# A change to a kernel

A Trainium2 kernel in raw Bass. Each change is traced through the code before it is run; then its result is given, and at the end why.

## The inputs

From the reference program:

~~~python
kernel_name = 'mk_adaln_d1_jaxref_r8_0dc757'
~~~

The reference program's inputs, by name, type and shape:

~~~text
L0_attn_x: float32 [8, 512, 256]
L0_attn_w_in: float32 [1280, 256]
L0_attn_w_out: float32 [256, 256]
L0_ffn_w_gate_up: float32 [2048, 256]
L0_ffn_w_proj: float32 [256, 1024]
L0_c: float32 [8, 256]
L0_wmod: float32 [256, 1536]
~~~

## The kernel

This version passes the check below. Parts that the changes do not touch are left out, as marked.

~~~python
import numpy as np
import concourse.bass as bass
from concourse import mybir
from contextlib import ExitStack
def adaln_attention_ffn_kernel(nc, x, w_in, w_out, w_gate_up, w_proj, c, wmod, gate_rows, out):
    fp32, fp16, bf16, i32 = mybir.dt.float32, mybir.dt.float16, mybir.dt.bfloat16, mybir.dt.int32
    ALU, ACT, AX = mybir.AluOpType, mybir.ActivationFunctionType, mybir.AxisListType
    P = 128
    B, S, D = x.shape
    HID = w_gate_up.shape[0] // 2
    NT = S // P
    NC = D // P
    NM = w_in.shape[0] // P
    NH = HID // P
    HEADS, CHUNK, GROUP = 16, 64, 64
    HD = D // HEADS
# ... lines 17 to 26 left out
    Q, K, V, A, G = range(5)
    ORDER = [2 * kind + h for kind in (A, K, V, G, Q) for h in range(NC)]
    SA, CA, GA, SB, CB, GB = range(6)
    ctx = ExitStack()
    with ctx:
        def sb(name, shape, dt=fp32):
            return ctx.enter_context(nc.sbuf_tensor(name, shape, dt))
        def sem(name):
            return ctx.enter_context(nc.semaphore(name))
        x_all = sb("x_all", [P, B, NT, D])
        ident = sb("ident", [P, P])
        ident16 = sb("ident16", [P, P], bf16)
        ones = sb("ones", [P, P])
# ... lines 40 to 42 left out
        win_hi = sb("win_hi", [P, NC, NM * P], fp16)
        win_lo = sb("win_lo", [P, NC, NM * P], fp16)
        woutT = sb("woutT", [P, NC, D])
        wguT = sb("wguT", [P, NC, 2 * HID], bf16)
        wprojT = sb("wprojT", [P, NH, D], bf16)
# ... lines 48 to 50 left out
        cols_f = sb("cols_f", [P, B, 2 * NC + 3])
        one_col = sb("one_col", [P, 3])
# ... lines 53 to 55 left out
        WU, WP = 2 * HID // P * D, D // P * HID
        WUNIT = 2 * S
        wraw = sb("wraw", [P, WU + WP])
# ... lines 59 to 75 left out
        w_peak = sb("w_peak", [P, 1])
        w_peak1 = sb("w_peak1", [1, 1])
# ... lines 78 to 84 left out
        xn2 = ffn_in[:, 0].rearrange("p (t d) -> p t d", d=D)
        h1 = sb("h1", [P, NC, S])
        h1_hi = sb("h1_hi", [P, NC, S], fp16)
        h1_lo = sb("h1_lo", [P, NC, S], fp16)
        h2 = ffn_in[:, 1].rearrange("p (c s) -> p c s", s=S)
        h2_hi = ffn_in[:, 2, 0:S].bitcast(fp16).rearrange("p (c s) -> p c s", s=S)
        h2_lo = ffn_in[:, 2, S:2 * S].bitcast(fp16).rearrange("p (c s) -> p c s", s=S)
        now_h1 = sb("now_h1", [P, 2 * NC])
        now_p = sb("now_p", [P, NM])
        now_f = sb("now_f", [P, 2 * NC + 3])
        decay = sb("decay", [P, NC, S])
        kv = sb("kv", [P, NC, S])
        v_t = sb("v_t", [P, NC, S])
        query = sb("query", [P, 2, NC * S])
        q_t = query[:, 0].rearrange("p (c s) -> p c s", s=S)
        q_sq = query[:, 1].rearrange("p (c s) -> p c s", s=S)
        gate = sb("gate", [P, NC, S])
# ... lines 102 to 104 left out
        memory = recur[:, 1].rearrange("p (c s) -> p c s", s=S)
        gv = recur[:, 2].rearrange("p (c s) -> p c s", s=S)
        QH = P // HD
# ... lines 108 to 116 left out
        ffn_g = sb("ffn_g", [P, NT, D])
        hidden_all = sb("hidden_all", [P, 2, 6 * S])
        hid_hl = hidden_all[:, :, :].rearrange("p a b -> p (a b)")[:, 0:8 * S].bitcast(fp16).rearrange(
            "p (m t k c) -> p m t k c", m=NH, t=NT, k=2)
        pick = sb("pick", [P, 2, P])
        late = wraw[:, :].rearrange("p (n s) -> p n s", s=S)
# ... lines 123 to 137 stand in the diff
                return wguT[:, k, 4 * n * P:4 * (n + 1) * P]
            first = 4 * (n - 4) + 2 * k
            return wprojT[:, first:first + 2, :].rearrange("p t d -> p (t d)")
        wmod_sb = ffn_in[:, :, :].rearrange("p a b -> p (a b)").rearrange("p (n m) -> p n m", m=6 * D)
# ... lines 142 to 146 left out
        ring = [ctx.enter_context(nc.psum_tensor(f"ring{n}", [P, S], fp32)) for n in range(4)]
        turn = [ctx.enter_context(nc.psum_tensor(f"turn{n}", [P, S], fp32)) for n in range(NC)]
        rows = [ctx.enter_context(nc.psum_tensor(f"rows{n}", [P, S], fp32)) for n in range(2)]
# ... lines 150 to 153 left out
        stored = sem("stored")
        blocks_ok = sem("blocks_ok")
        ident_ok, consts_ok, sel_ok = sem("ident_ok"), sem("consts_ok"), sem("sel_ok")
        c_silu, cT_ps, cT_ok, mod_ps, mod_ok = sem("c_silu"), sem("cT_ps"), sem("cT_ok"), sem("mod_ps"), sem("mod_ok")
        gc_ok = sem("gc_ok")
        gates_stored, gates_in = sem("gates_stored"), [sem("ga_in"), sem("gb_in")]
        peak_ok, peaks_ps, cols_ok = sem("peak_ok"), sem("peaks_ps"), sem("cols_ok")
        row_scales, win_scaled = sem("row_scales"), [sem("win_scaled_v"), sem("win_scaled_s")]
        win_ps, winhi_ok, winlo_ok = sem("win_ps"), sem("winhi_ok"), sem("winlo_ok")
        wout_ps, woutT_ok = sem("wout_ps"), sem("woutT_ok")
        v_setup = sem("v_setup")
        gc_steps = sem("gc_steps")
# ... lines 166 to 172 stand in the diff
        t1_ps, t2_ps = sem("t1_ps"), sem("t2_ps")
        h1_act, h1_ok, h2_act, h2_ok = sem("h1_act"), sem("h1_ok"), sem("h2_act"), sem("h2_ok")
        proj_ps, proj_read = sem("proj_ps"), sem("proj_read")
        nowp_ok, nowh_ok, nowf_ok = sem("nowp_ok"), sem("nowh_ok"), sem("nowf_ok")
        kv_ok, gated_ok = sem("kv_ok"), sem("gated_ok")
        v_at = sem("v_at")
        qsum_ps, qms_ok, seed_ok, newton, qrs_ok, qrs_ps, q_scaled = (
            sem("qsum_ps"), sem("qms_ok"), sem("seed_ok"), sem("newton"), sem("qrs_ok"), sem("qrs_ps"), sem("q_scaled"))
        qwide_ok = sem("qwide_ok")
        y_ok, wo_ps, x1_ok, wga_ok = sem("y_ok"), sem("wo_ps"), sem("x1_ok"), sem("wga_ok")
        gate_ps, up_ps, silu_ok, hid_ok = sem("gate_ps"), sem("up_ps"), sem("silu_ok"), sem("hid_ok")
        hi_ok, lo_ok = sem("hi_ok"), sem("lo_ok")
        h2_last = sem("h2_last")
        gram_ps, hms_ok, hrs_ok = sem("gram_ps"), sem("hms_ok"), sem("hrs_ok")
        down_ps, f_scaled, out_ok, last_out = sem("down_ps"), sem("f_scaled"), sem("out_ok"), sem("last_out")
# ... lines 188 to 200 stand in the diff
            def load_wmod(n):
                sp.dma_start(wmod_sb[:, :, n * S:(n + 1) * S],
                             wmod[:, n * S:(n + 1) * S].rearrange("(n p) m -> p n m", p=P)).then_inc(wmod_in[n], 16)
            sp.dma_start(c_sb[:, :], c).then_inc(c_in, 16)
            sp.dma_start(win[:, :, :], w_in.rearrange("(n p) m -> p n m", p=P)).then_inc(win_in, 16)
# ... lines 206 to 217 left out
            for n in range(2):
                sp.wait_ge(gc_ok, n + 1)
                sp.dma_start(gate_rows[n], gclamp[:, n]).then_inc(gates_stored, 16)
                sp.wait_ge(gates_stored, 16 * (n + 1))
                sp.dma_start(gates[:, n, :, :].rearrange("p b d -> p (b d)"),
                             gate_rows[n].rearrange("b d -> (b d)").partition_broadcast(P)).then_inc(gates_in[n], 16)
            x_rows = out.rearrange("b (n p) m -> b p n m", p=P)
            with sp.Fori(0, B - 1) as b:
# ... lines 226 to 235 stand in the diff
            return x_all[:, bass.ds(b, 1)].rearrange("p b n m -> p (b n) m")
        def row_of(table, b):
            if isinstance(b, int):
                return table[:, b]
            return table[:, bass.ds(b, 1)].rearrange("p b n -> p (b n)")
        def gate_of(b, which):
            if isinstance(b, int):
                return gates[:, which, b:b + 1]
            return gates[:, which, bass.ds(b, 1)]
# ... lines 245 to 333 left out
        def _(act):
# ... lines 335 to 345 left out
            def win_high(j):
                kind = WIN_ORDER[j]
                act.wait_ge(win_ps, j + 1)
                act.activation(win_hi[:, :, 2 * kind * P:2 * (kind + 1) * P].rearrange("p c (m k) -> p m c k", k=P),
                               win_bank[j][:, :].rearrange("p (m c k) -> p m c k", c=NC, k=P),
                               ACT.Copy).then_inc(winhi_ok, 1)
# ... lines 352 to 361 stand in the diff
                    ins = act.activation(wscale[u][:, k * S:(k + 1) * S], banks[k][:, :], ACT.Copy)
                ins.then_inc(wscale_ok, 1)
# ... lines 364 to 370 stand in the diff
                               scale=now[:, h:h + 1]).then_inc(done, 1)
                act.activation(hh_hi[:, h], turn[h][:, :], ACT.Identity, bias=now[:, NC + h:NC + h + 1],
                               scale=now[:, h:h + 1]).then_inc(done, 1)
            def take(now, table, b, done):
                act.activation(now[:, :], row_of(table, b), ACT.Copy).then_inc(done, 1)
            def modulate1(b):
                if not isinstance(b, int) or b > 0:
                    take(now_h1, cols_h1, b, nowh_ok)
                    act.wait_ge(nowh_ok, b)
# ... lines 380 to 409 stand in the diff
                        modulate_half(n - T2_AT + 1, h2, h2_hi, now_f, h2_act)
            def query_ms(b):
                act.wait_ge(qsum_ps, b + 1)
                act.activation(q_nms[:, :], rows[0][:, 0:QN], ACT.Identity, bias=one_col[:, 2:3], scale=-0.5 / HD)
                act.activation(q_ms[:, :], rows[0][:, 0:QN], ACT.Identity, bias=one_col[:, 1:2],
                               scale=1.0 / HD).then_inc(qms_ok, 1)
            def query_widen(b):
                act.wait_ge(qrs_ok, b + 1)
                act.activation(q_rs_wide[:, :].rearrange("p (q e) -> p q e", e=HD),
                               q_rs[:, :].unsqueeze(2).to_broadcast([P, QN, HD]), ACT.Copy).then_inc(qwide_ok, 1)
            def silu(f, m):
                act.wait_ge(gate_ps, f * NH + m + 1)
                act.activation(silu_g[:, m % 2], ring[2 * ((m + 1) % 2)][:, :], ACT.Silu,
                               scale=now_f[:, 2 * NC:2 * NC + 1]).then_inc(silu_ok, 1)
            def high(f, m):
# ... lines 425 to 433 stand in the diff
                        query_ms(b)
                    if m == WIDEN_AT and b is not None:
                        query_widen(b)
                high(f, NH - 1)
                if following is not None:
                    modulate1(following)
                if not isinstance(f, int) or f < B - 1:
                    act.wait_ge(hid_ok, (f + 1) * NH)
                    act.wait_ge(hms_ok, f + 1)
                    take(now_f, cols_f, f + 1, nowf_ok)
            mod_rows(0)
            for j in range(5):
                win_high(j)
# ... lines 447 to 493 stand in the diff
            projections(B - 1, B - 2)
            ffn(B - 2, B - 1)
            act.wait_ge(nowf_ok, B)
            act.wait_ge(t2_ps, B)
# ... lines 498 to 500 left out
        def _(dve):
# ... lines 502 to 563 left out
            def normalise(k, b, dst, tiles=range(NT), after=0, signal=False):
                dve.wait_ge(ln_rstd[k], b + 1 + after)
                for t in tiles:
                    ins = dve.tensor_scalar(dst[:, t], x_of(b)[:, t], meanvar[:, k, t, 0:1], rstd[:, k, t:t + 1],
                                            ALU.subtract, ALU.mult)
                if signal or tiles[-1] == NT - 1:
                    ins.then_inc(ln_xn[k], 1)
            def low_parts(n, hh, hh_hi, hh_lo, act_done, done, halves=range(NC)):
                for h in halves:
                    dve.wait_ge(act_done, (n * NC + h + 1) * 2)
                    dve.tensor_tensor(hh_lo[:, h], hh[:, h], hh_hi[:, h], ALU.subtract).then_inc(done, 1)
            def recurrence_prefix(b):
                for h in range(NC):
                    dve.wait_ge(proj_read, b * NM + h + 1)
                    dve.tensor_scalar(decay[:, h], decay[:, h], 0.5, 0.5, ALU.mult, ALU.add).then_inc(v_at, 1)
                    dve.wait_ge(v_at, b * V_AT + 4 * h + 1)
                    dve.tensor_scalar(decay[:, h], decay[:, h], 0.6, 0.9995, ALU.max, ALU.min).then_inc(v_at, 1)
                    dve.wait_ge(v_at, b * V_AT + 4 * h + 2)
                    dve.tensor_scalar(restart[:, h, 0:S:CHUNK], decay[:, h, 0:S:CHUNK], 1.0 / GUARD, None,
# ... lines 583 to 589 stand in the diff
                for h in range(NC):
                    dve.wait_ge(kv_ok, b * NC + h + 1)
# ... lines 592 to 600 stand in the diff
                                  ALU.bitwise_xor).then_inc(seed_ok, 1)
            def gate_half(b, h):
                if h == 0:
                    dve.wait_ge(proj_read, b * NM + 8)
                    dve.wait_ge(v_at, b * V_AT + 6 * NC)
# ... lines 606 to 637 left out
            def hidden(f, m):
                dve.wait_ge(silu_ok, f * NH + m + 1)
                dve.wait_ge(up_ps, f * NH + m + 1)
                dve.scalar_tensor_tensor(hid[:, m], ring[2 * ((m + 1) % 2) + 1][:, :],
                                         now_f[:, 2 * NC + 1:2 * NC + 2], silu_g[:, m % 2],
                                         ALU.mult, ALU.mult).then_inc(hid_ok, 1)
            def low(f, m):
# ... lines 645 to 652 stand in the diff
                    ins = dve.tensor_tensor_reduce(
                        out=gram, in0=gram,
# ... lines 655 to 669 stand in the diff
            first_ln(0)
            dve.wait_ge(mod_ok, 1)
# ... lines 672 to 684 left out
            def win_low(j):
# ... lines 686 to 688 left out
                dve.tensor_tensor(win_lo[:, :, at].rearrange("p c (m k) -> p m c k", k=P),
                                  win_bank[j][:, :].rearrange("p (m c k) -> p m c k", c=NC, k=P),
                                  win_hi[:, :, at].rearrange("p c (m k) -> p m c k", k=P),
                                  ALU.subtract).then_inc(winlo_ok, 1)
            for j in range(3):
                win_low(j)
            low_parts(0, h1, h1_hi, h1_lo, h1_act, h1_ok)
# ... lines 696 to 702 stand in the diff
                link(dve.tensor_tensor(mag, mag, scl, ALU.mult))
                link(dve.scalar_tensor_tensor(mag.bitcast(i32), w.bitcast(i32), SIGNS, mag.bitcast(i32),
                                              ALU.bitwise_and, ALU.bitwise_or))
                dve.tensor_tensor(mag, mag, w, ALU.subtract).then_inc(tern_ok, 1)
            def ffn_tiles(f, b=None, following=None, first=False):
                for m in range(NH):
# ... lines 709 to 711 left out
                    if 1 <= m <= NC and b is not None:
                        gate_half(b, m - 1)
                    if m == GW_AT and b is not None:
# ... lines 715 to 720 stand in the diff
                        normalise(0, following, xn1, range(XN_TILES))
                low(f, NH - 1)
                if following is not None:
                    normalise(0, following, xn1, range(XN_TILES, NT))
# ... lines 725 to 765 left out
            for h in range(NC):
                gate_half(0, h)
# ... lines 768 to 773 stand in the diff
            modulation_powers(1)
# ... lines 775 to 799 stand in the diff
            query_scale(1)
            combine(1)
            hidden_squares(0)
            low_parts(2, h1, h1_hi, h1_lo, h1_act, h1_ok)
# ... lines 804 to 809 left out
            for n in range(2):
                tiles = range(2 * n, 2 * n + 2)
                first_residual(f, (n,))
                dve.wait_ge(x1_ok, 2 * f + n + 1)
# ... lines 814 to 822 stand in the diff
                dve.tensor_scalar(dst[:, 1], turn[1][:, :], now_f[:, 1:2], now_f[:, NC + 1:NC + 2],
                                  ALU.mult, ALU.add).then_inc(h2_last, 1)
            low_parts(f, h2, h2_hi, h2_lo, h2_act, h2_ok, range(1))
            dve.wait_ge(h2_last, 2)
            dve.tensor_tensor(h2_lo[:, 1], h2[:, 1], h2_hi[:, 1], ALU.subtract).then_inc(h2_ok, 1)
# ... lines 828 to 838 stand in the diff
            pe.wait_ge(c_silu, 1)
            for h in range(NC):
                mm = pe.transpose(turn[0][:, h * B:(h + 1) * B], c_act[:, h * P:(h + 1) * P], ident[0:B, 0:B])
            mm.then_inc(cT_ps, 1)
# ... lines 843 to 865 left out
            def turn_tokens(src, done, tiles=range(NT)):
                for h in range(NC):
                    for t in tiles:
                        mm = pe.transpose(turn[h][:, t * P:(t + 1) * P], src[:, t, h * P:(h + 1) * P], ident[:, :])
                if tiles[-1] == NT - 1:
                    mm.then_inc(done, 1)
            def ln_turn1(b):
                pe.wait_ge(ln_xn[0], b + 1)
                turn_tokens(xn1, t1_ps)
# ... lines 875 to 903 stand in the diff
                    for h in range(NC):
                        at = (j * NC + h) * QH
                        mm = pe.matmul(rows[0][:, at:at + QH], q_sq[:, h, j * P:(j + 1) * P], head_sum[:, :],
                                       start=True, stop=True)
                mm.then_inc(qsum_ps, 1)
# ... lines 909 to 926 left out
            def gate_up(f, m, b=None):
                if m < 2 and b is not None:
                    pe.wait_ge(proj_read, b * NM + 8 + 2 * m)
                if m >= 2:
                    pe.wait_ge(silu_ok, f * NH + m - 1)
                    pe.wait_ge(hid_ok, f * NH + m - 1)
                for which, done in ((0, gate_ps), (1, up_ps)):
                    k, at = 0, (which * NH + m) * P
                    for h in range(NC):
                        if m == 0 and which == 0:
                            pe.wait_ge(h2_ok, f * NC + h + 1)
                        for r in (h2_hi, h2_lo):
                            mm = pe.matmul(ring[2 * ((m + 1) % 2) + which][:, :], wguT[:, h, at:at + P], r[:, h, :],
                                           start=(k == 0), stop=(k == 3))
                            k += 1
                    mm.then_inc(done, 1)
            def square_sums(n):
                for t in (2 * n, 2 * n + 1):
                    for m in range(NH):
                        mm = pe.matmul(ring[n][:, (t % 2) * 2 * P:(t % 2 + 1) * 2 * P], hid_hl[:, m, t, 0],
# ... lines 947 to 966 stand in the diff
                for k in range(2):
                    for j in range(4):
                        if n < 4:
                            at = n * WUNIT + j * D + k * P
                        else:
                            at = WU + (j % 2) * HID + (4 * (n - 4) + 2 * k + j // 2) * P
                        mm = pe.transpose(banks[k][:, j * P:(j + 1) * P], wraw[:, at:at + P], ident[:, :])
                mm.then_inc(wraw_ps, 1)
            def mean_unit(u, banks):
                pe.wait_ge(wmag_ok, u + 1)
                for k in range(2):
                    mm = pe.matmul(banks[k][:, :], block_mean[:, :], wmag[u][:, k * S:(k + 1) * S], start=True, stop=True)
                mm.then_inc(wmean_ps, 1)
# ... lines 980 to 988 stand in the diff
                for u in range(4):
                    for j in range(8):
                        at = (u * 8 + j) * 2
                        mm = pe.matmul(turn[0][:, at:at + 2], wscale[u][:, j * P:(j + 1) * P], ident16[:, 0:P:GROUP],
                                       start=True, stop=True)
                mm.then_inc(scales_ps, 1)
# ... lines 995 to 1008 left out
            pe.wait_ge(mod_ok, 1)
            turn_win(4)
            ln_turn1(0)
# ... lines 1012 to 1062 stand in the diff
                for m in range(NC):
                    mm = pe.transpose(ring[0][:, h * D + m * P:h * D + (m + 1) * P], wout[:, m, h * P:(h + 1) * P],
                                      ident[:, :])
            mm.then_inc(wout_ps, 1)
# ... lines 1067 to 1094 stand in the diff
                project(b, b - 1)
                for m in range(NH):
                    gate_up(b - 1, m, b)
                    if m == QSUM_AT:
# ... lines 1099 to 1103 left out
            attend_and_expand(B - 1)
            query_spread(B - 1)
            down(B - 2, (0, 1))
# ... lines 1107 to 1124 stand in the diff
    import numpy as _np
    import concourse.bacc as _bacc
    from concourse import mybir as _mybir
# ... lines 1128 to 1141 left out
~~~

## The check

Each version is built for the chip and then run in the instruction-level simulator with its race detector on. The run must end, and the outputs must be finite and agree with the reference within bounds. A version can fail by a data race, a semaphore race, a deadlock, NaN or inf, wrong values, a read of memory that it has not written, or a refusal by the build. The simulator fills memory that was never written with NaN and refuses most reads of bytes that still belong to an earlier tile.

## Change 1, to the kernel above

~~~diff
--- before.py
+++ after.py
@@ -123,15 +123,16 @@
         hid = late[:, 0:NH]
         silu_g = late[:, NH:NH + 2]
         hid_ms, hid_rs = late[:, NH + 3, 0:NT], late[:, NH + 3, NT:2 * NT]
-        w_bf = hidden_all[:, 0].bitcast(bf16)
         UNITS = (0, 2, 1, 3, 4, 5)
-        def unit_spaces(u):
+        def unit_raw(u, k):
             n = UNITS[u]
-            if n < 4:
-                return [wraw[:, n * WUNIT + k * S:n * WUNIT + (k + 1) * S].bitcast(bf16) for k in range(2)]
-            return [wraw[:, WU + k * HID + (n - 4) * S:WU + k * HID + (n - 3) * S].bitcast(bf16) for k in range(2)]
-        wide = [unit_spaces(u) for u in range(6)]
-        wmag, wscale = [part[0] for part in wide], [part[1] for part in wide]
+            at = n * WUNIT + k * S if n < 4 else WU + k * HID + (n - 4) * S
+            return wraw[:, at:at + S].bitcast(bf16)
+        def unit_space(at):
+            return hidden_all[:, at // (6 * S), at % (6 * S):at % (6 * S) + S].bitcast(bf16)
+        w_bf = [unit_space(at * S) for at in (0, 1, 2, 3, 8, 9)]
+        wmag = [unit_raw(u, 0) for u in range(4)] + [unit_space(at * S) for at in (10, 11)]
+        wscale = [unit_raw(u, 1) for u in range(6)]
         def unit_target(u, k):
             n = UNITS[u]
             if n < 4:
@@ -166,7 +167,7 @@
         wraw_ps, wbf_ok, wmag_ok = sem("wraw_ps"), sem("wbf_ok"), sem("wmag_ok")
         wmean_ps, wscale_ok = sem("wmean_ps"), sem("wscale_ok")
         tern_ok, wsum_ps, wT_ok = sem("tern_ok"), sem("wsum_ps"), sem("wT_ok")
-        scales_ps = sem("scales_ps")
+        scales_ps, nowf_first = sem("scales_ps"), sem("nowf_first")
         wpk_ok, wpk_ps = sem("wpk_ok"), sem("wpk_ps")
         ln_own, ln_agg, ln_stats, ln_rstd, ln_xn = (
             [sem(f"{name}{k + 1}") for k in range(2)] for name in ("ln_own", "ln_agg", "ln_stats", "ln_rstd", "ln_xn"))
@@ -188,13 +189,17 @@
         WIN_ORDER = (A, K, V, G, Q)
         win_bank = ring[0:4] + rows[0:1]
         mod_bank = (rows[0], rows[1], rows[1])
+        last_bank = rows[0:2] + ring[2:4]
         STEPS = 4
+        LAST_TILES = ((0, 2), (2, 1), (3, 1))
         T2_AT = 6
         QSUM_AT = 0
         XN_AT, XN_TILES = 5, 2
         WIDEN_AT = 6
         GW_AT = 4
         LN_AT = 2
+        TERN_AT, SUM_AT = (1, 3), (3, 5)
+        TARGET_BANKS = (turn, turn, rows, rows, rows, rows)
         block = ctx.enter_context(nc.Block())
         @block.sync
         def _(sp):
@@ -226,10 +231,11 @@
                 sp.wait_ge(out_ok, b + 1)
                 sp.dma_start(x_rows[bass.ds(b, 1)].rearrange("b p n m -> p (b n) m"),
                              x_all[:, bass.ds(b, 1)].rearrange("p b n m -> p (b n) m")).then_inc(stored, 16)
-            for n in range(2):
+            for n, (first, count) in enumerate(LAST_TILES):
+                at = slice(first, first + count)
                 sp.wait_ge(last_out, n + 1)
-                sp.dma_start(x_rows[B - 1][:, 2 * n:2 * n + 2], x_all[:, B - 1, 2 * n:2 * n + 2]).then_inc(stored, 16)
-            sp.wait_ge(stored, 16 * (B + 1))
+                sp.dma_start(x_rows[B - 1][:, at], x_all[:, B - 1, at]).then_inc(stored, 16)
+            sp.wait_ge(stored, 16 * (B - 1 + len(LAST_TILES)))
         def x_of(b):
             if isinstance(b, int):
                 return x_all[:, b]
@@ -352,10 +358,9 @@
             def round_unit(u, banks):
                 act.wait_ge(wraw_ps, u + 1)
                 for k in range(2):
-                    act.activation(w_bf[:, u * WUNIT + k * S:u * WUNIT + (k + 1) * S], banks[k][:, :],
-                                   ACT.Copy).then_inc(wbf_ok, 1)
+                    act.activation(w_bf[u][:, k * S:(k + 1) * S], banks[k][:, :], ACT.Copy).then_inc(wbf_ok, 1)
                 act.wait_ge(wbf_ok, 2 * u + 2)
-                act.activation(wmag[u], w_bf[:, u * WUNIT:(u + 1) * WUNIT], ACT.Abs, scale=2.0).then_inc(wmag_ok, 1)
+                act.activation(wmag[u], w_bf[u], ACT.Abs, scale=2.0).then_inc(wmag_ok, 1)
             def scale_unit(u, banks):
                 act.wait_ge(wmean_ps, u + 1)
                 for k in range(2):
@@ -364,7 +369,7 @@
             def store_unit(u):
                 act.wait_ge(wsum_ps, u + 1)
                 for k in range(2):
-                    ins = act.activation(unit_target(u, k), rows[k][:, :], ACT.Copy)
+                    ins = act.activation(unit_target(u, k), TARGET_BANKS[u][k][:, :], ACT.Copy)
                 ins.then_inc(wT_ok, 1)
             def modulate_half(h, hh, hh_hi, now, done):
                 act.activation(hh[:, h], turn[h][:, :], ACT.Identity, bias=now[:, NC + h:NC + h + 1],
@@ -380,30 +385,31 @@
                 act.wait_ge(t1_ps, b + 1)
                 for h in range(NC):
                     modulate_half(h, h1, h1_hi, now_h1, h1_act)
-            def projections(b, f=None, between=None):
-                if isinstance(b, int) and b == 0:
-                    act.wait_ge(cols_ok, 2)
+            def evacuate(b, n):
+                m = ORDER[n]
+                kind, h = m // NC, m % NC
+                act.wait_ge(proj_ps, b * NM + n + 1)
+                src, scale = ring[n % 4][:, :], now_p[:, m:m + 1]
+                if kind == A:
+                    ins = act.activation(decay[:, h], src, ACT.Tanh, bias=one_col[:, 0:1], scale=scale)
+                elif kind == K:
+                    ins = act.activation(kv[:, h], src, ACT.Tanh, scale=scale)
+                elif kind == V:
+                    ins = act.activation(v_t[:, h], src, ACT.Copy, scale=scale)
+                elif kind == G:
+                    ins = act.activation(gate[:, h], src, ACT.Tanh, scale=scale)
+                else:
+                    act.activation(q_sq[:, h], src, ACT.Square, scale=scale)
+                    ins = act.activation(q_t[:, h], src, ACT.Copy, scale=scale)
+                ins.then_inc(proj_read, 1)
+            def take_projection_scales(b):
                 take(now_p, cols_p, b, nowp_ok)
                 act.wait_ge(nowp_ok, b + 1)
-                for n, m in enumerate(ORDER):
-                    kind, h = m // NC, m % NC
-                    act.wait_ge(proj_ps, b * NM + n + 1)
-                    src, scale = ring[n % 4][:, :], now_p[:, m:m + 1]
-                    if kind == A:
-                        ins = act.activation(decay[:, h], src, ACT.Tanh, bias=one_col[:, 0:1], scale=scale)
-                    elif kind == K:
-                        ins = act.activation(kv[:, h], src, ACT.Tanh, scale=scale)
-                    elif kind == V:
-                        ins = act.activation(v_t[:, h], src, ACT.Copy, scale=scale)
-                    elif kind == G:
-                        ins = act.activation(gate[:, h], src, ACT.Tanh, scale=scale)
-                    else:
-                        act.activation(q_sq[:, h], src, ACT.Square, scale=scale)
-                        ins = act.activation(q_t[:, h], src, ACT.Copy, scale=scale)
-                    ins.then_inc(proj_read, 1)
-                    if between is not None:
-                        between(n)
-                    if f is not None and T2_AT - 1 <= n < T2_AT - 1 + NC:
+            def projections(b, f):
+                take_projection_scales(b)
+                for n in range(NM):
+                    evacuate(b, n)
+                    if T2_AT - 1 <= n < T2_AT - 1 + NC:
                         if n == T2_AT - 1:
                             act.wait_ge(nowf_ok, f + 1)
                             act.wait_ge(t2_ps, f + 1)
@@ -425,9 +431,11 @@
                 act.wait_ge(hid_ok, f * NH + m + 1)
                 act.activation(hid_hl[:, m, :, 0], hid[:, m].rearrange("p (t c) -> p t c", c=P),
                                ACT.Copy).then_inc(hi_ok, 1)
-            def ffn(f, b=None, following=None):
+            def ffn(f, b=None, following=None, first=False):
                 for m in range(NH):
                     silu(f, m)
+                    if first and m in SUM_AT:
+                        store_unit(4 + SUM_AT.index(m))
                     if m >= 1:
                         high(f, m - 1)
                     if m == QSUM_AT and b is not None:
@@ -447,47 +455,51 @@
             act.wait_ge(cols_ok, 1)
             modulate1(0)
             mod_rows(1)
-            def first_units(n):
+            act.wait_ge(cols_ok, 2)
+            take_projection_scales(0)
+            for n in range(NM):
+                evacuate(0, n)
                 if n == 3:
                     round_unit(0, rows)
                 elif n == 6:
                     round_unit(1, rows)
-            def later_units(n):
-                if n == 0:
-                    store_unit(0)
-                elif n == 1:
-                    store_unit(1)
-                elif n == 2:
-                    round_unit(4, rows)
-                elif n == 3:
-                    scale_unit(4, rows)
-                elif n == 4:
-                    round_unit(5, rows)
-                elif n == 5:
-                    scale_unit(5, rows)
-                    act.wait_ge(cols_ok, 2 + NC + 1)
-                    take(now_f, cols_f, 0, nowf_ok)
-                elif n == 7:
-                    store_unit(2)
-                elif n == 8:
-                    store_unit(3)
-            projections(0, between=first_units)
             mod_rows(2)
             query_ms(0)
             scale_unit(0, ring[2:4])
             scale_unit(1, ring[0:2])
+            modulate1(1)
             round_unit(2, ring[2:4])
             act.wait_ge(wout_ps, 1)
             act.activation(woutT[:, :, :].rearrange("p c m -> p (c m)"), ring[0][:, :], ACT.Copy, scale=0.5).then_inc(woutT_ok, 1)
             scale_unit(2, rows)
+            round_unit(3, turn)
             query_widen(0)
-            modulate1(1)
-            round_unit(3, ring[2:4])
-            scale_unit(3, ring[0:2])
-            projections(1, 0, between=later_units)
-            store_unit(4)
-            store_unit(5)
-            ffn(0, 1, 2)
+            take_projection_scales(1)
+            for n in range(8):
+                evacuate(1, n)
+            scale_unit(3, rows)
+            for n in range(8, NM):
+                evacuate(1, n)
+            store_unit(0)
+            act.wait_ge(gc_ok, 2)
+            act.wait_ge(peaks_ps, 2)
+            round_unit(4, rows)
+            store_unit(1)
+            scale_unit(4, rows)
+            act.wait_ge(cols_ok, 2 + NC)
+            act.activation(now_f[:, 0:2 * NC], cols_f[:, 0, 0:2 * NC], ACT.Copy).then_inc(nowf_first, 1)
+            act.wait_ge(nowf_first, 1)
+            act.wait_ge(t2_ps, 1)
+            for h in range(NC):
+                modulate_half(h, h2, h2_hi, now_f, h2_act)
+            round_unit(5, rows)
+            scale_unit(5, rows)
+            store_unit(2)
+            store_unit(3)
+            act.wait_ge(cols_ok, 2 + NC + 1)
+            act.activation(now_f[:, 2 * NC:], cols_f[:, 0, 2 * NC:], ACT.Copy).then_inc(nowf_ok, 1)
+            act.wait_ge(nowf_ok, 1)
+            ffn(0, 1, 2, first=True)
             with act.Fori(2, B - 1) as i:
                 projections(i, i - 1)
                 ffn(i - 1, i, i + 1)
@@ -583,7 +595,7 @@
                                       ALU.mult).then_inc(v_at, 1)
                     dve.wait_ge(v_at, b * V_AT + 4 * h + 3)
                     dve.tensor_tensor_scan(prefix[:, h], decay[:, h], restart[:, h], 0.0, ALU.mult, ALU.max).then_inc(v_at, 1)
-            def recurrence(b):
+            def key_value(b):
                 for h in range(NC):
                     dve.wait_ge(proj_read, b * NM + 5 + h)
                     dve.tensor_tensor(kv[:, h], kv[:, h], v_t[:, h], ALU.mult).then_inc(kv_ok, 1)
@@ -592,9 +604,13 @@
                     if h == 0:
                         dve.wait_ge(v_at, b * V_AT + 4 * NC)
                     dve.scalar_tensor_tensor(kv[:, h], prefix[:, h], 1.0, kv[:, h], ALU.min, ALU.mult).then_inc(v_at, 1)
+            def memory_scan(b, h):
+                dve.wait_ge(v_at, b * V_AT + 4 * NC + h + 1)
+                dve.tensor_tensor_scan(memory[:, h], decay[:, h], kv[:, h], 0.0, ALU.mult, ALU.add).then_inc(v_at, 1)
+            def recurrence(b):
+                key_value(b)
                 for h in range(NC):
-                    dve.wait_ge(v_at, b * V_AT + 4 * NC + h + 1)
-                    dve.tensor_tensor_scan(memory[:, h], decay[:, h], kv[:, h], 0.0, ALU.mult, ALU.add).then_inc(v_at, 1)
+                    memory_scan(b, h)
             def query_seed(b):
                 dve.wait_ge(qms_ok, b + 1)
                 dve.tensor_scalar(seed[:, :], q_ms[:, :].bitcast(i32), 1, -1, ALU.logical_shift_right,
@@ -645,8 +661,8 @@
                 dve.wait_ge(hi_ok, f * NH + m + 1)
                 dve.tensor_tensor(hid_hl[:, m, :, 1], hid[:, m].rearrange("p (t c) -> p t c", c=P),
                                   hid_hl[:, m, :, 0], ALU.subtract).then_inc(lo_ok, 1)
-            def hidden_squares(f):
-                for t in range(NT):
+            def hidden_squares(f, tiles=range(NT)):
+                for t in tiles:
                     if t % 2 == 0:
                         dve.wait_ge(gram_ps, f * 2 + t // 2 + 1)
                     gram = ring[t // 2][:, (t % 2) * 2 * P:(t % 2 + 1) * 2 * P]
@@ -655,15 +671,18 @@
                         in1=pick[:, :, :].rearrange("p k c -> p (k c)"), scale=1.0,
                         scalar=now_f[:, 2 * NC + 2:2 * NC + 3], op0=ALU.mult, op1=ALU.add,
                         accum_out=hid_ms[:, t:t + 1])
-                ins.then_inc(hms_ok, 1)
-            def scale_ffn(f, tiles=range(NT)):
+                if tiles[-1] == NT - 1:
+                    ins.then_inc(hms_ok, 1)
+            def scale_tile(f, t, src):
+                g = gate_of(f, 1).rearrange("p b d -> p (b d)")
+                dve.scalar_tensor_tensor(ffn_g[:, t], src, hid_rs[:, t:t + 1], g, ALU.mult,
+                                         ALU.mult).then_inc(f_scaled, 1)
+            def scale_ffn(f):
                 dve.wait_ge(hrs_ok, f + 1)
-                for t in tiles:
+                for t in range(NT):
                     if t % 2 == 0:
                         dve.wait_ge(down_ps, f * NT + t + 2)
-                    g = gate_of(f, 1).rearrange("p b d -> p (b d)")
-                    dve.scalar_tensor_tensor(ffn_g[:, t], rows[t // 2][:, (t % 2) * D:(t % 2 + 1) * D],
-                                             hid_rs[:, t:t + 1], g, ALU.mult, ALU.mult).then_inc(f_scaled, 1)
+                    scale_tile(f, t, rows[t // 2][:, (t % 2) * D:(t % 2 + 1) * D])
             def first_ln(b):
                 ln_statistics(0, b)
             dve.wait_ge(x_in[0], 16)
@@ -696,7 +715,7 @@
             for j in range(3, 5):
                 win_low(j)
             def ternary(u):
-                w, mag, scl = w_bf[:, u * WUNIT:(u + 1) * WUNIT], wmag[u], wscale[u]
+                w, mag, scl = w_bf[u], wmag[u], wscale[u]
                 dve.wait_ge(wscale_ok, u + 1)
                 link(dve.tensor_scalar(scl, scl, SCALE_MIN, None, ALU.max))
                 link(dve.tensor_tensor(mag, mag, scl, ALU.is_gt))
@@ -715,6 +734,8 @@
                         gate_weights(b)
                     if first and m == LN_AT:
                         first_ln(following)
+                    if first and m in TERN_AT:
+                        ternary(4 + TERN_AT.index(m))
                     if m >= 1:
                         low(f, m - 1)
                     if following is not None and m == XN_AT:
@@ -768,6 +789,7 @@
             normalise(0, 1, xn1)
             query_seed(0)
             ternary(0)
+            low_parts(1, h1, h1_hi, h1_lo, h1_act, h1_ok)
             dve.wait_ge(mod_ok, 3)
             modulation_peaks(1)
             ternary(1)
@@ -775,25 +797,24 @@
             for h in range(NC):
                 dve.tensor_tensor(cols_f[:, :, h], modT[:, 6 + h], s2, ALU.mult)
                 dve.tensor_tensor(cols_f[:, :, NC + h], modT[:, 4 + h], s2, ALU.mult).then_inc(cols_ok, 1)
-            low_parts(1, h1, h1_hi, h1_lo, h1_act, h1_ok)
             query_scale(0)
             dve.wait_ge(gates_in[0], 16)
             dve.wait_ge(woutT_ok, 1)
             gate_weights(0)
             combine(0)
-            ternary(2)
+            recurrence_prefix(1)
             first_residual(0)
             second_ln(0)
+            ternary(2)
+            normalise(1, 0, xn2)
             ternary(3)
-            normalise(1, 0, xn2)
+            low_parts(0, h2, h2_hi, h2_lo, h2_act, h2_ok)
             peak_of_scales()
-            recurrence_prefix(1)
+            key_value(1)
             scale_peak()
+            memory_scan(1, 0)
             hidden_powers()
-            ternary(4)
-            low_parts(0, h2, h2_hi, h2_lo, h2_act, h2_ok)
-            ternary(5)
-            recurrence(1)
+            memory_scan(1, 1)
             for b in range(2, B):
                 dve.wait_ge(x_in[b], 16)
             ffn_tiles(0, 1, 2, first=True)
@@ -814,9 +835,10 @@
                 for t in tiles:
                     ln_tile(1, f, t)
                 ln_combine(1, f, tiles)
-            hidden_squares(f - 1)
             for n in range(2):
-                normalise(1, f, xn2, range(2 * n, 2 * n + 2), after=n, signal=True)
+                tiles = range(2 * n, 2 * n + 2)
+                normalise(1, f, xn2, tiles, after=n, signal=True)
+                hidden_squares(f - 1, tiles)
             dve.wait_ge(t2_ps, f + 1)
             dve.wait_ge(nowf_ok, f + 1)
             for dst in (h2, h2_hi):
@@ -828,11 +850,14 @@
             scale_ffn(f - 1)
             ffn_tiles(f)
             hidden_squares(f)
-            for n in range(2):
-                scale_ffn(f, range(2 * n, 2 * n + 2))
-                dve.wait_ge(f_scaled, f * NT + 2 * n + 2)
-                xs = x_all[:, f, 2 * n:2 * n + 2]
-                dve.tensor_tensor(xs, xs, ffn_g[:, 2 * n:2 * n + 2], ALU.add).then_inc(last_out, 1)
+            dve.wait_ge(hrs_ok, f + 1)
+            for first, count in LAST_TILES:
+                for t in range(first, first + count):
+                    dve.wait_ge(down_ps, f * NT + t + 1)
+                    scale_tile(f, t, last_bank[t][:, 0:D])
+                dve.wait_ge(f_scaled, f * NT + first + count)
+                xs = x_all[:, f, first:first + count]
+                dve.tensor_tensor(xs, xs, ffn_g[:, first:first + count], ALU.add).then_inc(last_out, 1)
         @block.tensor
         def _(pe):
             pe.wait_ge(ident_ok, 1)
@@ -875,29 +900,26 @@
             def ln_turn2(b):
                 pe.wait_ge(ln_xn[1], b + 1)
                 turn_tokens(xn2, t2_ps)
-            def project(b, f=None, sums=True, between=None):
-                if sums:
-                    pe.wait_ge(hms_ok, b - 1)
-                for n, m in enumerate(ORDER):
-                    if f is None and n != 9:
-                        pe.wait_ge(winlo_ok, n + 1 if n < 4 else 5 if n == 8 else 4)
-                    if n == T2_AT and f is not None:
+            def project_tile(b, n):
+                m, k = ORDER[n], 0
+                for h in range(NC):
+                    if n == 0:
+                        pe.wait_ge(h1_ok, b * NC + h + 1)
+                    w_hi, w_lo = win_hi[:, h, m * P:(m + 1) * P], win_lo[:, h, m * P:(m + 1) * P]
+                    for w, r in ((w_hi, h1_hi), (w_hi, h1_lo), (w_lo, h1_hi)):
+                        mm = pe.matmul(ring[n % 4][:, :], w, r[:, h, :], start=(k == 0), stop=(k == 5))
+                        k += 1
+                mm.then_inc(proj_ps, 1)
+            def project(b, f):
+                pe.wait_ge(hms_ok, b - 1)
+                for n in range(NM):
+                    if n == T2_AT:
                         ln_turn2(f)
                     if n >= 4:
                         pe.wait_ge(proj_read, b * NM + n - 3)
-                    elif n >= 2 and f is not None:
+                    elif n >= 2:
                         pe.wait_ge(x1_ok, f * 2 + n - 1)
-                    k = 0
-                    for h in range(NC):
-                        if n == 0:
-                            pe.wait_ge(h1_ok, b * NC + h + 1)
-                        w_hi, w_lo = win_hi[:, h, m * P:(m + 1) * P], win_lo[:, h, m * P:(m + 1) * P]
-                        for w, r in ((w_hi, h1_hi), (w_hi, h1_lo), (w_lo, h1_hi)):
-                            mm = pe.matmul(ring[n % 4][:, :], w, r[:, h, :], start=(k == 0), stop=(k == 5))
-                            k += 1
-                    mm.then_inc(proj_ps, 1)
-                    if between is not None:
-                        between(n)
+                    project_tile(b, n)
             def query_sums(b):
                 pe.wait_ge(proj_read, b * NM + NM)
                 for j in range(NT):
@@ -947,20 +969,19 @@
                                        hid_hl[:, m, t].rearrange("p k c -> p (k c)"),
                                        start=(m == 0), stop=(m == NH - 1))
                 mm.then_inc(gram_ps, 1)
-            def down(f, tiles):
+            def down_part(f, t, m, dst):
+                for part in range(2):
+                    mm = pe.matmul(dst, hid_hl[:, m, t, part], wprojT[:, m, :],
+                                   start=(m == 0 and part == 0), stop=(m == NH - 1 and part == 1))
+                if m == NH - 1:
+                    mm.then_inc(down_ps, 1)
+            def down(f, tiles, parts=range(NH)):
                 for t in tiles:
-                    n = t // 2
-                    k = 0
-                    for m in range(NH):
+                    for m in parts:
                         if t == 0 and m in (0, NH - 2, NH - 1):
                             done = max(m + 1, NH - 2)
                             pe.wait_ge(lo_ok, f * NH + done)
-                        for part in range(2):
-                            mm = pe.matmul(rows[n][:, (t % 2) * D:(t % 2 + 1) * D],
-                                           hid_hl[:, m, t, part], wprojT[:, m, :],
-                                           start=(k == 0), stop=(k == 2 * NH - 1))
-                            k += 1
-                    mm.then_inc(down_ps, 1)
+                        down_part(f, t, m, rows[t // 2][:, (t % 2) * D:(t % 2 + 1) * D])
             def turn_unit(u, banks):
                 n = UNITS[u]
                 pe.wait_ge(wu_in if n < 4 else wp_in, 16)
@@ -980,9 +1001,9 @@
             def sum_unit(u):
                 pe.wait_ge(tern_ok, u + 1)
                 for k in range(2):
-                    pe.matmul(rows[k][:, :], ident16[:, :], w_bf[:, u * WUNIT + k * S:u * WUNIT + (k + 1) * S],
-                              start=True, stop=False)
-                    mm = pe.matmul(rows[k][:, :], ident16[:, :], wmag[u][:, k * S:(k + 1) * S], start=False, stop=True)
+                    bank, at = TARGET_BANKS[u][k], slice(k * S, (k + 1) * S)
+                    pe.matmul(bank[:, :], ident16[:, :], w_bf[u][:, at], start=True, stop=False)
+                    mm = pe.matmul(bank[:, :], ident16[:, :], wmag[u][:, at], start=False, stop=True)
                 mm.then_inc(wsum_ps, 1)
             def gather_scales():
                 pe.wait_ge(tern_ok, 4)
@@ -1012,51 +1033,30 @@
             pe.wait_ge(cols_ok, 1)
             modulation(1)
             pe.wait_ge(sel_ok, 2)
-            def first_units(n):
+            pe.wait_ge(blocks_ok, 3)
+            pe.wait_ge(mod_ok, 2)
+            for n in range(NM):
+                if n < 4 or n == 8:
+                    pe.wait_ge(winlo_ok, 5 if n == 8 else n + 1)
+                if n >= 4:
+                    pe.wait_ge(proj_read, n - 3)
+                project_tile(0, n)
                 if n == 2:
                     pe.wait_ge(winlo_ok, 5)
                     turn_unit(0, rows)
                 elif n == 5:
-                    pe.wait_ge(wmag_ok, 1)
+                    pe.wait_ge(wbf_ok, 2)
                     turn_unit(1, rows)
-            def later_units(n):
-                if n == 0:
-                    pe.wait_ge(wT_ok, 1)
-                    sum_unit(1)
-                elif n == 1:
-                    pe.wait_ge(wT_ok, 2)
-                    turn_unit(4, rows)
-                elif n == 2:
-                    mean_unit(4, rows)
-                elif n == 3:
-                    pe.wait_ge(wscale_ok, 5)
-                    turn_unit(5, rows)
-                    gather_scales()
-                elif n == 4:
-                    mean_unit(5, rows)
-                    pe.wait_ge(wpk_ok, 1)
-                    pe.transpose(turn[0][0:1, 128:256], w_peak[:, :], ident[:, :]).then_inc(wpk_ps, 1)
-                elif n == 5:
-                    pe.wait_ge(wpk_ok, 2)
-                    pe.matmul(turn[0][:, 256:257], ones[0:1, :], w_peak1[:, :], start=True, stop=True).then_inc(wpk_ps, 1)
-                    pe.wait_ge(wpk_ok, 3)
-                elif n == 6:
-                    pe.wait_ge(wscale_ok, 6)
-                    sum_unit(2)
-                elif n == 7:
-                    pe.wait_ge(wT_ok, 3)
-                    sum_unit(3)
-            pe.wait_ge(blocks_ok, 3)
-            pe.wait_ge(mod_ok, 2)
-            project(0, sums=False, between=first_units)
-            pe.wait_ge(wmag_ok, 2)
+            pe.wait_ge(wbf_ok, 4)
             modulation(2)
             pe.wait_ge(proj_read, 8)
             mean_unit(0, ring[2:4])
+            pe.wait_ge(proj_read, NM)
             query_sums(0)
             mean_unit(1, ring[0:2])
             pe.wait_ge(wscale_ok, 1)
             turn_unit(2, ring[2:4])
+            ln_turn1(1)
             pe.wait_ge(wscale_ok, 2)
             pe.wait_ge(wout_in, 16)
             for h in range(NC):
@@ -1067,28 +1067,63 @@
             pe.wait_ge(qms_ok, 1)
             pe.wait_ge(mod_ok, 3)
             mean_unit(2, rows)
-            ln_turn1(1)
-            turn_unit(3, ring[2:4])
+            pe.wait_ge(h1_act, 2 * NC * 2)
+            turn_unit(3, turn)
+            pe.wait_ge(woutT_ok, 1)
+            for n in range(2):
+                project_tile(1, n)
             pe.wait_ge(wscale_ok, 3)
             turn_modulation(1)
-            pe.wait_ge(h1_act, 2 * NC * 2)
+            pe.wait_ge(wbf_ok, 6)
+            for n in range(2, 4):
+                project_tile(1, n)
+            pe.wait_ge(wbf_ok, 8)
             query_spread(0)
-            pe.wait_ge(woutT_ok, 1)
-            mean_unit(3, ring[0:2])
+            for n in range(4, 8):
+                pe.wait_ge(proj_read, NM + n - 3)
+                project_tile(1, n)
+            pe.wait_ge(cols_ok, 2 + NC)
+            mean_unit(3, rows)
+            pe.wait_ge(proj_read, NM + 8)
             output_projection(0)
-            pe.wait_ge(cols_ok, 2 + NC)
+            for n in range(8, NM):
+                project_tile(1, n)
             sum_unit(0)
             pe.wait_ge(wscale_ok, 4)
-            project(1, 0, sums=False, between=later_units)
-            pe.wait_ge(wT_ok, 4)
-            sum_unit(4)
-            pe.wait_ge(wT_ok, 5)
-            sum_unit(5)
+            turn_unit(4, rows)
+            pe.wait_ge(wT_ok, 1)
+            sum_unit(1)
+            mean_unit(4, rows)
+            pe.wait_ge(wT_ok, 2)
+            ln_turn2(0)
+            pe.wait_ge(wscale_ok, 5)
+            turn_unit(5, rows)
+            mean_unit(5, rows)
+            pe.wait_ge(wscale_ok, 6)
+            sum_unit(2)
+            pe.wait_ge(wT_ok, 3)
+            sum_unit(3)
+            pe.wait_ge(h2_act, 2 * NC)
+            gather_scales()
+            for m in range(NH):
+                if m == NH // 2:
+                    pe.wait_ge(wT_ok, 4)
+                gate_up(0, m, 1)
+                if m == 0:
+                    pe.wait_ge(wpk_ok, 1)
+                    pe.transpose(turn[0][0:1, 128:256], w_peak[:, :], ident[:, :]).then_inc(wpk_ps, 1)
+                    pe.wait_ge(wT_ok, 4)
+                    query_sums(1)
+                elif m == 1:
+                    pe.wait_ge(wpk_ok, 2)
+                    pe.matmul(turn[0][:, 256:257], ones[0:1, :], w_peak1[:, :], start=True, stop=True).then_inc(wpk_ps, 1)
+                elif m in SUM_AT:
+                    if m == SUM_AT[0]:
+                        pe.wait_ge(qms_ok, 2)
+                    else:
+                        pe.wait_ge(wT_ok, 5)
+                    sum_unit(4 + SUM_AT.index(m))
             pe.wait_ge(wT_ok, 6)
-            for m in range(NH):
-                gate_up(0, m, 1)
-                if m == QSUM_AT:
-                    query_sums(1)
             ffn_out(0, 1)
             output_projection(1)
             def attend_and_expand(b):
@@ -1107,18 +1142,28 @@
             output_projection(B - 1)
             square_sums(0)
             square_sums(1)
-            down(B - 2, (2, 3))
             for n in range(2):
                 pe.wait_ge(ln_xn[1], B + n)
                 turn_tokens(xn2, t2_ps, range(2 * n, 2 * n + 2))
+                if n == 0:
+                    down(B - 2, (2,), range(NH // 2))
+            down(B - 2, (2,), range(NH // 2, NH))
+            down(B - 2, (3,))
             for m in range(NH):
                 if m == 1:
                     pe.wait_ge(hms_ok, B - 1)
                 gate_up(B - 1, m)
-            down(B - 1, (0,))
+            f = B - 1
+            pe.wait_ge(lo_ok, f * NH + NH - 2)
+            for t in range(2):
+                for m in range(NH - 2):
+                    down_part(f, t, m, last_bank[t][:, 0:D])
+            pe.wait_ge(lo_ok, f * NH + NH)
             square_sums(0)
             square_sums(1)
-            down(B - 1, (1, 2, 3))
+            for t in range(NT):
+                for m in range(NH - 2 if t < 2 else 0, NH):
+                    down_part(f, t, m, last_bank[t][:, 0:D])
 _INS = ['L0_attn_x', 'L0_attn_w_in', 'L0_attn_w_out', 'L0_ffn_w_gate_up', 'L0_ffn_w_proj', 'L0_c', 'L0_wmod']
 _OUTS = [((8, 512, 256), 'float32')]
 def kernel(**inputs):
~~~

### Trace

**1. The hunks in order.**
- Spaces: `w_bf` becomes a list in `hidden_all` at S-units 0-3, 8, 9. `wmag[4:6]` go to units 10, 11. `wscale` stays in `wraw`.
- Semaphore: `nowf_first`.
- Constants: `last_bank`, `LAST_TILES`, `TERN_AT`, `SUM_AT`, `TARGET_BANKS` (units 0, 1 in `turn`).
- SP: three final stores.
- ACT: `round_unit` and `store_unit` operands, `evacuate`, two-part `now_f`, stores inside `ffn`.
- DVE: split `key_value` and `memory_scan`, `hidden_squares` by tiles, `scale_tile`, ternaries 4 and 5 inside `ffn_tiles`, reordered setup, new tail.
- PE: `project_tile`, `down_part`, setup interleaving, peak steps and sums 4, 5 inside `gate_up`, new tail.

**2. Space overlays.** The out shape gives B=8, S=512, D=256, so NT=4 and NC=2. `hid_hl` fills 8·S fp32, which is 8192 fp16 = NH·4·2·128, so NH=8 and HID=1024. WU=4096 and WP=2048.
- Does `high(0, m)` overwrite `w_bf[4]`, still needed in `ffn`? `hid_hl` covers units 0-7, while `w_bf[4:6]` and `wmag[4:6]` are units 8-11. Disjoint.
- `hid` is `late[0:8]` and `silu_g` is `late[8:10]`. `wscale[4]` sits at 4096+1024 = `late[10]`, and `wscale[5]` is `late[11]`. `hid_ms` shares `late[11]`, but `hidden_squares(0)` follows `ternary(5)` on DVE, and `gather_scales` reads only units 0-3.
- `late[8:10]` holds raw data of n=4, 5 at k=0. Both transposes precede `gate_up(0,0)`, whose `gate_ps` gates the first silu.
- Units 8-11 may have had an earlier tenant. Those lines are left out; ACT adds waits on `gc_ok` 2 and `peaks_ps` 2.

**3. Rows after rounding.** `turn_unit(1, rows)` now waits `wbf_ok` 2 instead of `wmag_ok` 1. The two activations counted are the only readers of the banks; `wmag` is computed from `w_bf`. `mean_unit` still waits `wmag_ok`. Closed.

**4. Bank `turn` in setup.** `ln_turn1(1)` follows `project(0)`, which waited `h1_ok` and so both reads of the old contents. `wait_ge(h1_act, 8)` precedes `turn_unit(3, turn)`. `wbf_ok` 8 precedes `query_spread(0)`, whose bank is in left-out lines. `sum_unit(0)` comes after `output_projection(0)`, whose own wait is left out; if that is `y_ok`, `query_scale(0)` has finished. `sum_unit(1)` waits `wT_ok` 1, `ln_turn2(0)` waits `wT_ok` 2, and `gather_scales` comes after `h2_act` 4, the value after two halves of two increments.

**5. Banks `ring` for image 1.** Tile 0 waits `woutT_ok`. Tile 1 uses ring[1], freed by `wscale_ok` 2. Tiles 2, 3 wait `wbf_ok` 6. Tiles 4-7 wait `proj_read` 11-14. The output projection waits 18, covering tiles 4-7, and tiles 8, 9 reuse rings 0, 1 after that same wait. `gate_up(0,0)` writes rings 2, 3; `first_residual(0)` comes before `normalise(1,0,xn2)`, which `ln_turn2(0)` waited for. `gate_up(0,1)` waits `proj_read` 20.

**6. Does ACT overwrite image 0's buffers too early?** `project(1)` now starts before `output_projection(0)`. `evacuate(1,0)` writes `decay`, read by image 0's memory scan. Tile 0 waits `h1_ok` 3, from `low_parts(1,...)`. On DVE that stands after `gate_half(0,h)`, which itself waits `v_at` 6·NC, the end of the scans. So `decay`, `kv` and `v_t` are free. `q_t` is written only by tiles 8 and 9, issued by PE after the output projection. `gate` is safe if `combine` reads only `gv`; its body is left out. `recurrence_prefix(1)` now stands before `first_residual(0)`; whether y shares space with `prefix` is also left out.

**7. Image 1 inputs.** `modulate1(1)` overwrites `h1` after `t1_ps` 2, which PE raises after all `project(0)` matmuls; the Trainium skill's TensorE page states that matmuls complete in program order. `low_parts(1)` waits `h1_act` 6 and 8. PE reaches that transpose after `wscale_ok` 1 only, and ACT reaches `modulate1(1)` after `scale_unit(1)`. No cycle.

**8. Rows after the image 1 projection.** `mean_unit(3, rows)` waits `cols_ok` 4, the value after the two `cols_f` increments. `turn_unit(4)` waits `wscale_ok` 4. `mean_unit(4)` waits `wmag_ok` 5, later than the round's reads. `turn_unit(5)` waits `wscale_ok` 5. `mean_unit(5)` waits `wmag_ok` 6. `sum_unit(2)` waits `wscale_ok` 6, `sum_unit(3)` waits `wT_ok` 3. Each reader has finished before the next writer.

**9. Weights read before all are stored.** `gate_up` m=0..3 reads columns 0-511 and 1024-1535, i.e. n=0 and n=2, which are units 0 and 1: `wT_ok` 2 was waited. At m=4 the wait is `wT_ok` 4. The down matrix is units 4 and 5, covered by `wT_ok` 6 before `ffn_out`.

**10. Cycle through the peak?** ACT waits `cols_ok` 5 before `silu(0,0)`. DVE raises it in `hidden_powers`, which needs `wpk_ps` 2, after `scale_peak`. PE gives the first after `gate_up(0,0)` and the second after `gate_up(0,1)`; neither waits silu because m<2. `h2_ok` comes from `low_parts`, before `peak_of_scales` on DVE. `query_sums(1)` needs `wT_ok` 4, which ACT raises before waiting for 5. No cycle. The removed `wpk_ok` 3 wait protected `turn[0]`; the next token transpose waits `ln_xn[0]` 3, after `hidden_powers` in DVE order, and `query_spread(1)`, issued before it, waits `qwide_ok` 2, which ACT raises after its `cols_ok` 5 wait.

**11. Units 4 and 5 in the FFN.** DVE m=1 runs `ternary(4)`, with `wscale_ok` 5 already up. PE after m=3 waits `qms_ok` 2, raised by ACT at m=0, then `tern_ok` 5. ACT at m=3 issues `silu(0,3)` before `store_unit(4)`, so DVE can do `hidden(0,3)`. DVE m=3 runs `ternary(5)`; `low(0,2)` waits for ACT's `high(0,2)`, behind the store whose sum needs only `tern_ok` 5. At m=5 PE waits `wT_ok` 5 and `tern_ok` 6, both reachable. Rows[0] was read by `query_ms(1)` before unit 4's sum.

**12. Two-part `now_f`.** Columns 0..3 are copied and waited through `nowf_first` before the modulation. Columns 4..6 follow, and `nowf_ok` rises once to 1, so later counts `f+1` hold.

**13. Split recurrence.** `key_value(1)` makes `v_at` base+8 → +10; scans wait +9 and +10 and bring +12 = 6·NC. `gate_half(1)` expects that.

**14. Tail, image B-2.** Both Grams are issued before PE waits `ln_xn[1]`, so DVE's interleaved `hidden_squares` cannot block. `hms_ok` rises only for tiles ending in 3. The split of `down` tile 2 starts only at m=0, part 0. Transposes between the halves write `turn`, another bank, so the Trainium skill's PSUM page on zero regions leaves the sum alone.

**15. Tail, last image.** Parts m=0..5 go to rows[0] and rows[1] after `lo_ok` f·8+6, by which time DVE has passed `scale_ffn(f-1)`. Grams take rings 0, 1 after `lo_ok` f·8+8. Tiles 2, 3 take rings 2, 3, last read at m=6. Each tile has its own bank, so DVE reads of a finished tile do not collide with the next. `down_ps` f·4+1..4 and `f_scaled` f·4+2, 3, 4 match. Stores total 7+3 = 10, and the final wait is 16·10.

**16. Weighing.** No printed line gives a fault. The riskiest access is ACT's `evacuate(1,0)` into `decay` before `output_projection(0)`, closed by the `h1_ok` 3 wait in `project_tile`. What remains open is the left-out wait of the output projection, the left-out bank of `query_spread(0)`, and the left-out aliases of y, `gate`, and units 8-11. The forecast is a pass.

Verdict before the run: it passes the check (chance of passing: 80 in 100).

### Result

The version passed the check. It also gave the right result on a Trainium2 chip.

## Why change 1 passed

A near version read memory that it had not written, or went out of bounds:

~~~text
RuntimeError: Attempt to read data for sbuf tensor cols_f (id: 21) accessed memory that's partially uninitialized
~~~

From that version to this one:

~~~diff
--- before.py
+++ after.py
@@ -488,5 +488,5 @@
             scale_unit(4, rows)
             act.wait_ge(cols_ok, 2 + NC)
-            take(now_f, cols_f, 0, nowf_first)
+            act.activation(now_f[:, 0:2 * NC], cols_f[:, 0, 0:2 * NC], ACT.Copy).then_inc(nowf_first, 1)
             act.wait_ge(nowf_first, 1)
             act.wait_ge(t2_ps, 1)
~~~

`cols_f` has 2·NC+3 = 7 columns per image. At `act.wait_ge(cols_ok, 2 + NC)`, a count of 4, only the four modulation columns from the `modT` products are written. The last three are awaited at `act.wait_ge(cols_ok, 2 + NC + 1)`. Their writer is in a left-out body, likely `hidden_powers()`, which follows `scale_peak()` on DVE.

The near version put `take(now_f, cols_f, 0, nowf_first)` at the early wait. `take` copies the whole row, hence "cols_f ... partially uninitialized". The message names no columns; 4 to 6 are the likely ones. The passing version copies `0:2 * NC` early, the only columns `modulate_half` needs, and `2 * NC:` after count 5, before `ffn` reads them.

Moving the full wait earlier would not serve. By the printed order, PE issues the peak transpose after `gate_up(0, 0, 1)`, which needs `h2_ok`, hence ACT's `h2_act`; ACT would be waiting for the peak first. That variant was not run.

The deciding rule comes from the code and the message: a copy may read only bytes already written, so it must be ordered after their writers, here by the `cols_ok` count it waits for. The previous kernel took the whole row after count 5.

The early image 1 evacuation is held by `h1_ok` 3, which follows `gate_half(0,h)` on DVE.

The trace in hindsight. The forecast was right. Step 12 met the place that decided it, the two-part `now_f`, and step 10 supplied the reason for the delay: `cols_ok` 5 comes only after the peak steps behind `gate_up(0,0)` and `gate_up(0,1)`. Step 12 did not name who writes columns 4 to 6, and the final step ranked `evacuate(1,0)` as riskiest instead. Steps 2, 4 and 6 rested on left-out lines for the earlier tenant of units 8-11, the wait of the output projection, and the aliases of y and `gate`; step 10's placing of the fifth increment in `hidden_powers` did too. The pass shows no fault from these in the simulator, and the chip run gave the right result.

To carry over. When a copy of a table row is moved ahead of the last producer of that row, check column by column which writes the earlier semaphore count covers, and whether waiting for the full row there would close a cycle.
